# Masked multi-head cross-attention with output projection, residual and layer normalisation

A Trainium2 kernel in raw Bass, and a series of changes to it. Each change is traced through the code, then its result is given.

The kernel handles eight chunks of 512 queries, two per batch, against 64 context keys and 16 heads in two groups `j` of eight heads. TensorE projects queries, keys and values, computes a maximum pass (`max_scores`) and then the shifted scores, the weighted values with their denominators, and the output projection. ScalarE makes the rounded high parts, evacuates queries and takes exponentials; VectorE reduces maxima, divides, adds the residual and takes moments; GpSimd prepares masks, key blocks and most of the normalisation. SP issues the chunk loads, the copies into `q_mask` and the stores. Each engine runs one unrolled stream in which the stages of neighbouring chunks are interleaved, buffers rotate over two to four slots, PSUM banks such as `ps_w[:, 0]` are shared between stages, and counting semaphores order all accesses across engines.

## The inputs

The reference program's inputs, by name, type and shape:

~~~text
x: float32 [4, 1024, 256]
ctx_1024: float32 [4, 64, 256]
mask_BxSxS2_ik1: int32 [4, 1024, 64]
L0_xattn_w_q: float32 [256, 256]
L0_xattn_b_q: float32 [256]
L0_xattn_w_k: float32 [256, 256]
L0_xattn_b_k: float32 [256]
L0_xattn_w_v: float32 [256, 256]
L0_xattn_b_v: float32 [256]
L0_xattn_w_o: float32 [256, 256]
L0_xattn_b_o: float32 [256]
L0_xattn_ln_gamma: float32 [256]
L0_xattn_ln_beta: float32 [256]
~~~

## The kernel

This version passes the check below.

~~~python
from contextlib import ExitStack
import numpy as np
import concourse.bass as bass
from concourse import mybir
F32 = mybir.dt.float32
F32R = mybir.dt.float32r
I32 = mybir.dt.int32
ALU = mybir.AluOpType
ACT = mybir.ActivationFunctionType
AX_X = mybir.AxisListType.X
P = 128
BATCHES, QUERIES, KEYS, D = 4, 1024, 64, 256
HEADS = 16
DK = D // HEADS
CHUNK = 512
TILES = CHUNK // P
PER_BATCH = QUERIES // CHUNK
CHUNKS = BATCHES * PER_BATCH
PAIRS = HEADS // 2
QUADS = 4
PC = D // P
SCALE = float(DK) ** -0.5
BIG = 2.0 ** 100
EPS = 1e-5
NQ, NM = 3, 4
BLOCKS = CHUNK // 32
IDENT, PAIR_BLOCK, HALF_BLOCK = 0, P, P + 2
SELECT = HALF_BLOCK + 4
ONES = SELECT + 4
CONSTS = ONES + 32
def build(nc, xT, x, maskT, ctxT, wq, wk, wv, wo, bias_cols, bias_rows, consts, out):
    with ExitStack() as ctx:
        def sb(name, shape, dt=F32):
            return ctx.enter_context(nc.sbuf_tensor(name, shape, dt))
        def bank(name, n=1):
            return ctx.enter_context(nc.psum_tensor(name, [P, n, 512], F32))
        def sem(name):
            return ctx.enter_context(nc.semaphore(name))
        con = sb("con", [P, CONSTS])
        bcol = sb("bcol", [P, 4])
        brow = sb("brow", [P, 4, D])
        ctx_t = sb("ctx_t", [P, PC, BATCHES + 1, KEYS])
        wq_sb = sb("wq_sb", [P, PC, D])
        wk_sb = sb("wk_sb", [P, PC, D])
        wv_sb = sb("wv_sb", [P, PC, D])
        wo_sb = sb("wo_sb", [P, PC, D])
        wq_h = sb("wq_h", [P, PC, D], F32R)
        wq_l = sb("wq_l", [P, PC, D], F32R)
        both_id = sb("both_id", [P, 2, KEYS], F32R)
        select = sb("select", [P, 2, 2, KEYS], F32R)
        kt = sb("kt", [P, 2, BATCHES, KEYS])
        k_pair = sb("k_pair", [P, BATCHES, 2, 2, KEYS])
        k_half = sb("k_half", [P, 2, 2, 2, 4, KEYS], F32R)
        v_bd = sb("v_bd", [P, BATCHES, PAIRS, 32])
        xt_sb = sb("xt_sb", [P, 2, PC, CHUNK])
        xt_h = sb("xt_h", [P, 2, PC, CHUNK], F32R)
        xt_l = sb("xt_l", [P, 2, PC, CHUNK], F32R)
        m_sb = sb("m_sb", [P, 2, CHUNK], I32)
        mask = sb("mask", [P, NM, CHUNK], F32R)
        q_sb = sb("q_sb", [P, NQ, 2, CHUNK])
        q_mask = sb("q_mask", [P, 2, 2, 2, CHUNK], F32R)
        nmax = sb("nmax", [P, 2, TILES, P])
        neg = sb("neg", [P, 2, CHUNK], F32R)
        probs = sb("probs", [P, 2, QUADS, CHUNK])
        den_t = sb("den_t", [P, BLOCKS, 32])
        rec_t = sb("rec_t", [P, BLOCKS, 2])
        rec = sb("rec", [P, CHUNK])
        cn = sb("cn", [P, 2, 2, CHUNK])
        x_sb = sb("x_sb", [P, 3, TILES, D])
        res = sb("res", [P, 2, TILES, D])
        stat = sb("stat", [P, 2, TILES, 6])
        mv = sb("mv", [P, 2, TILES, 2])
        veps = sb("veps", [P, 2, TILES])
        rstd = sb("rstd", [P, 2, TILES])
        nmean = sb("nmean", [P, 2, TILES])
        shift = sb("shift", [P, 2, TILES])
        half_neg = sb("half_neg", [P, TILES])
        y = sb("y", [P, 2, TILES, D])
        ps_s = bank("ps_s", 4)
        ps_c = bank("ps_c")
        ps_d = bank("ps_d")
        ps_w = bank("ps_w", 2)
        in_con, in_ctx, in_wk, in_wq, in_wv, in_wo, in_rows, in_bias = (sem(n) for n in (
            "in_con", "in_ctx", "in_wk", "in_wq", "in_wv", "in_wo", "in_rows", "in_bias"))
        in_xt = [sem(f"in_xt{i}") for i in range(2)]
        in_mask = [sem(f"in_mask{i}") for i in range(2)]
        in_x = [sem(f"in_x{i}") for i in range(3)]
        k_done, v_done, q_done, max_done, turn_done = (sem(n) for n in (
            "k_done", "v_done", "q_done", "max_done", "turn_done"))
        s_done, pv_done, pd_done, o_done = sem("s_done"), sem("pv_done"), sem("pd_done"), sem("o_done")
        wqh_done, const_done, kid_done, xh_done, qe_done = (sem(n) for n in (
            "wqh_done", "const_done", "kid_done", "xh_done", "qe_done"))
        e_done, neg_done, y_done = sem("e_done"), sem("neg_done"), sem("y_done")
        wql_done, kt_done, vbd_done, nm_done = (sem(n) for n in ("wql_done", "kt_done", "vbd_done", "nm_done"))
        dent_done, rect_done, rec_done, cn_done = (sem(n) for n in ("dent_done", "rect_done", "rec_done", "cn_done"))
        res_done, bn_done, mv_done = sem("res_done"), sem("bn_done"), sem("mv_done")
        last_gam_done, last_bet_done = sem("last_gam_done"), sem("last_bet_done")
        fill_done, khalf_done, kpair_done, xl_done, mask_done, xb_done = (sem(n) for n in (
            "fill_done", "khalf_done", "kpair_done", "xl_done", "mask_done", "xb_done"))
        ln_done, gam_done, bet_done = sem("ln_done"), sem("gam_done"), sem("bet_done")
        mk_in = [sem(f"mk_in{i}") for i in range(2)]
        q_in = [[sem(f"q_in{j}_{i}") for i in range(2)] for j in range(2)]
        stored = [sem(f"stored{i}") for i in range(2)]
        LAST = CHUNKS - 1
        GROUPS = 2 * CHUNKS
        HALVES = 2 * TILES
        def rows(half):
            return slice(64 * half, 64 * half + 64)
        def quad_rows(quad):
            return slice(32 * quad, 32 * quad + 32)
        def query_bank(c, j):
            return ps_s[:, j] if c == 0 else ps_s[:, 0] if (c, j) == (1, 0) else ps_w[:, 0]
        def max_bank(c, i):
            return ps_s[:, 2 + i % 2] if c == 0 else ps_w[:, 1]
        def value_bank(b):
            return (ps_c, ps_d)[b // 2]
        def out_bank(c, i):
            n = 2 * c + i - (2 * LAST - 3)
            return ps_w[:, n % 2 if n >= 0 else 0]
        def y_of(c):
            return xt_sb[:, c % 2].rearrange("p a (t d) -> p (a t) d", d=D) if c == LAST else y[:, c % 2]
        def new_batch(step):
            return step // 2 + 1 if step % 2 == 0 and step // 2 + 1 < BATCHES else None
        block = ctx.enter_context(nc.Block())
        @block.sync
        def _(sp):
            def load_xt(c):
                if c >= 2:
                    sp.wait_ge(xl_done, c - 1)
                    sp.wait_ge(xh_done, c - 1)
                sp.dma_start(xt_sb[:, c % 2], xT[c]).then_inc(in_xt[c % 2], 16)
            def load_mask(c):
                if c >= 2:
                    sp.wait_ge(mask_done, c - 1)
                sp.dma_start(m_sb[:, c % 2], maskT[c].unsqueeze(0).to_broadcast([2, KEYS, CHUNK])
                             ).then_inc(in_mask[c % 2], 16)
            def load_x(c):
                if c >= 3:
                    sp.wait_ge(res_done, 2 * (c - 2))
                sp.dma_start(x_sb[:, c % 3], x[c]).then_inc(in_x[c % 3], 16)
            def copy_mask(c):
                sp.wait_ge(mask_done, c + 1)
                if c >= 2:
                    sp.wait_ge(max_done, HALVES * (c - 1))
                for half in range(2):
                    other = rows(1 - half)
                    sp.dma_start(q_mask[other, c % 2, half].bitcast(F32),
                                 mask[other, c % NM].bitcast(F32).unsqueeze(1).to_broadcast([64, 2, CHUNK])
                                 ).then_inc(mk_in[c % 2], 16)
            def copy_queries(c, j):
                sp.wait_ge(qe_done, 2 * c + j + 1)
                if c >= 2:
                    sp.wait_ge(max_done, HALVES * (c - 1))
                for half in range(2):
                    sp.dma_start(q_mask[rows(half), c % 2, half, j].bitcast(F32), q_sb[rows(half), c % NQ, j]
                                 ).then_inc(q_in[j][c % 2], 16)
            def store(c):
                sp.wait_ge(bet_done, 2 * (c + 1))
                sp.dma_start(out[c], y_of(c)).then_inc(stored[c % 2], 16)
            def store_half(c, i):
                if (c, i) == (LAST - 1, 0):
                    sp.wait_ge(bet_done, 2 * c + 1)
                elif c == LAST - 1:
                    sp.wait_ge(last_bet_done, 1)
                else:
                    sp.wait_ge(last_bet_done, 1 + 2 * (i + 1))
                two = slice(2 * i, 2 * i + 2)
                sp.dma_start(out[c, :, two], y_of(c)[:, two]).then_inc(stored[c % 2], 16)
            sp.dma_start(wq_sb[:], wq).then_inc(in_wq, 16)
            load_xt(0)
            load_mask(0)
            load_xt(1)
            sp.dma_start(wv_sb[:], wv).then_inc(in_wv, 16)
            load_mask(1)
            sp.dma_start(brow[:], bias_rows.to_broadcast([P, 4, D])).then_inc(in_rows, 16)
            copy_mask(0)
            load_mask(2)
            load_xt(2)
            copy_queries(0, 0)
            copy_mask(1)
            copy_queries(0, 1)
            load_xt(3)
            load_mask(3)
            sp.dma_start(wo_sb[:], wo).then_inc(in_wo, 16)
            load_x(0)
            copy_queries(1, 0)
            copy_queries(1, 1)
            load_x(1)
            load_x(2)
            for s in range(CHUNKS):
                if s + 4 < CHUNKS:
                    load_xt(s + 4)
                    load_mask(s + 4)
                if s + 2 < CHUNKS:
                    copy_mask(s + 2)
                if s >= 2 and s + 1 < CHUNKS:
                    load_x(s + 1)
                if s >= 3:
                    store(s - 3)
                if s + 2 < CHUNKS:
                    copy_queries(s + 2, 0)
                    copy_queries(s + 2, 1)
            store(LAST - 2)
            for c, i in ((LAST - 1, 1), (LAST - 1, 0), (LAST, 0), (LAST, 1)):
                store_half(c, i)
            for c in (LAST - 1, LAST):
                sp.wait_ge(stored[c % 2], 16 * (c // 2 + 2))
        @block.tensor
        def _(pe):
            def project_keys():
                pe.wait_ge(in_ctx, 16)
                pe.wait_ge(in_wk, 16)
                for j in range(2):
                    for d in range(PC):
                        mm = pe.matmul(ps_w[:, 1, j * 256:j * 256 + 256], wk_sb[:, d, j * P:(j + 1) * P],
                                       ctx_t[:, d, 0:BATCHES], start=d == 0, stop=d == PC - 1)
                mm.then_inc(k_done, 1)
            def project_values(b):
                if b == 0:
                    pe.wait_ge(in_wv, 16)
                for d in range(PC):
                    mm = pe.matmul(value_bank(b)[:, 0, (b % 2) * 256:(b % 2) * 256 + 256],
                                   ctx_t[:, d, b:b + 2].rearrange("p b k -> p (b k)"), wv_sb[:, d],
                                   start=d == 0, stop=d == PC - 1)
                mm.then_inc(v_done, 1)
            def project_queries(c, j, part=range(PC)):
                if 0 in part:
                    pe.wait_ge(xh_done, c + 1)
                    if (c, j) == (0, 0):
                        pe.wait_ge(wqh_done, 1)
                        pe.wait_ge(wql_done, 1)
                    if (c, j) == (1, 0):
                        pe.wait_ge(qe_done, 1)
                    elif c >= 2 and 2 * c + j < 7:
                        pe.wait_ge(qe_done, 2 * c + j)
                    elif c >= 2:
                        pe.wait_ge(res_done, 2 * c + j - 6)
                    pe.wait_ge(xl_done, c + 1)
                for d in part:
                    for w, a in ((wq_h, xt_h), (wq_l, xt_h), (wq_h, xt_l)):
                        mm = pe.matmul(query_bank(c, j), w[:, d, j * P:(j + 1) * P], a[:, c % 2, d],
                                       start=d == 0 and w is wq_h and a is xt_h,
                                       stop=d == PC - 1 and a is xt_l)
                if PC - 1 in part:
                    mm.then_inc(q_done, 1)
            def max_scores(c, i):
                j, t = divmod(i, TILES)
                b = c // PER_BATCH
                if i == 0:
                    pe.wait_ge(mk_in[c % 2], 16 * 2 * (c // 2 + 1))
                    pe.wait_ge(khalf_done, 4 * (b + 1))
                    pe.wait_ge(kid_done, 2 if b == 0 else 4)
                if t == 0:
                    pe.wait_ge(q_in[j][c % 2], 16 * 2 * (c // 2 + 1))
                if c == 0:
                    if i >= 2:
                        pe.wait_ge(nm_done, i - 1)
                elif i == 0:
                    pe.wait_ge(neg_done, c)
                else:
                    pe.wait_ge(nm_done, HALVES * c + i)
                for half in range(2):
                    mm = pe.matmul(max_bank(c, i)[:, half * 256:half * 256 + 256],
                                   q_mask[:, c % 2, half, j, t * P:(t + 1) * P],
                                   k_half[:, b % 2, half, j].rearrange("p h k -> p (h k)"),
                                   start=True, stop=True)
                mm.then_inc(max_done, 1)
            def turn_max(c):
                pe.wait_ge(nm_done, HALVES * (c + 1))
                if c == 0:
                    pe.wait_ge(in_con, 16)
                    pe.wait_ge(kt_done, 2)
                for t in range(TILES):
                    mm = pe.transpose(ps_w[:, 1, t * P:(t + 1) * P], nmax[:, c % 2, t], con[:, IDENT:IDENT + P])
                mm.then_inc(turn_done, 1)
            def scores(c, j):
                g = 2 * c + j
                b = c // PER_BATCH
                if g == 0:
                    pe.wait_ge(qe_done, 3)
                    pe.wait_ge(nm_done, HALVES)
                    pe.wait_ge(const_done, 2)
                    pe.wait_ge(kpair_done, 2)
                else:
                    pe.wait_ge(qe_done, g + 1)
                    pe.wait_ge(e_done, QUADS * g)
                for quad in range(QUADS):
                    r = quad_rows(quad)
                    pe.matmul(ps_s[:, quad], k_pair[r, b, j].rearrange("p h k -> p (h k)"), q_sb[r, c % NQ, j],
                              start=True, stop=False)
                pe.wait_ge(mask_done, c + 1)
                for quad in range(QUADS):
                    r = rows(quad % 2)
                    pe.matmul(ps_s[:, quad], both_id[r].rearrange("p h k -> p (h k)"), mask[r, c % NM],
                              start=False, stop=False)
                pe.wait_ge(neg_done, c + 1)
                for quad in range(QUADS):
                    r = slice(32 * quad, 32 * quad + 4)
                    pe.matmul(ps_s[:, quad], select[r, j].rearrange("p h k -> p (h k)"), neg[r, c % 2],
                              start=False, stop=True).then_inc(s_done, 1)
            def values(c, j):
                g = 2 * c + j
                b = c // PER_BATCH
                if g == 0:
                    pe.wait_ge(vbd_done, 5)
                else:
                    pe.wait_ge(cn_done, g)
                for quad in range(QUADS):
                    pe.wait_ge(e_done, QUADS * g + quad + 1)
                    mm = pe.matmul(ps_c[quad_rows(quad), 0], v_bd[:, b, QUADS * j + quad], probs[:, g % 2, quad],
                                   start=True, stop=True)
                mm.then_inc(pv_done, 1)
                for quad in range(QUADS):
                    mm = pe.matmul(ps_d[quad_rows(quad), 0], con[:, ONES:ONES + 32], probs[:, g % 2, quad],
                                   start=True, stop=True)
                mm.then_inc(pd_done, 1)
            def output(c, i, t):
                if t == 0:
                    if (c, i) == (0, 0):
                        pe.wait_ge(in_wo, 16)
                    pe.wait_ge(cn_done, 2 * (c + 1))
                    n = 2 * c + i
                    if n + 6 < GROUPS:
                        pe.wait_ge(qe_done, n + 7)
                    elif n < 2 * LAST - 2:
                        pe.wait_ge(res_done, n)
                    elif n == 2 * LAST - 2:
                        pe.wait_ge(neg_done, CHUNKS)
                    else:
                        pe.wait_ge(res_done, n - 1)
                for j in range(PC):
                    mm = pe.matmul(out_bank(c, i)[:, t * 256:t * 256 + 256],
                                   cn[:, c % 2, j, (2 * i + t) * P:(2 * i + t + 1) * P], wo_sb[:, j],
                                   start=j == 0, stop=j == PC - 1)
                if t == 1:
                    mm.then_inc(o_done, 1)
            project_keys()
            project_queries(0, 0)
            project_queries(0, 1)
            project_values(0)
            project_values(1)
            max_scores(0, 0)
            project_values(2)
            max_scores(0, 1)
            project_values(3)
            max_scores(0, 2)
            for j in range(2):
                for d in range(PC):
                    project_queries(1, j, (d,))
                    max_scores(0, 3 + 2 * j + d)
            max_scores(0, 7)
            turn_max(0)
            for s in range(CHUNKS):
                front, ahead = s + 1, s + 2
                scores(s, 0)
                if front < CHUNKS:
                    max_scores(front, 0)
                if s >= 2:
                    output(s - 2, 1, 0)
                if front < CHUNKS:
                    max_scores(front, 1)
                if s >= 2:
                    output(s - 2, 1, 1)
                if front < CHUNKS:
                    max_scores(front, 2)
                if s >= 1:
                    values(s - 1, 1)
                if front < CHUNKS:
                    max_scores(front, 3)
                if ahead < CHUNKS:
                    project_queries(ahead, 0)
                scores(s, 1)
                if front < CHUNKS:
                    max_scores(front, 4)
                if s >= 1:
                    output(s - 1, 0, 0)
                if front < CHUNKS:
                    max_scores(front, 5)
                if s >= 1:
                    output(s - 1, 0, 1)
                if front < CHUNKS:
                    max_scores(front, 6)
                values(s, 0)
                if front < CHUNKS:
                    max_scores(front, 7)
                if ahead < CHUNKS:
                    project_queries(ahead, 1)
                if front < CHUNKS:
                    turn_max(front)
            for t in range(2):
                output(LAST - 1, 1, t)
            values(LAST, 1)
            for i in range(2):
                for t in range(2):
                    output(LAST, i, t)
        @block.scalar
        def _(act):
            def high_x(c):
                act.wait_ge(in_xt[c % 2], 16 * (c // 2 + 1))
                if c >= 2:
                    act.wait_ge(q_done, 2 * (c - 1))
                act.activation(xt_h[:, c % 2], xt_sb[:, c % 2], ACT.Copy).then_inc(xh_done, 1)
            def queries_out(c, j):
                act.wait_ge(q_done, 2 * c + j + 1)
                if c >= NQ:
                    act.wait_ge(s_done, PAIRS * (c - NQ + 1))
                    act.wait_ge(max_done, HALVES * (c - NQ + 1))
                act.activation(q_sb[:, c % NQ, j], query_bank(c, j), ACT.Identity,
                               bias=bcol[:, j:j + 1]).then_inc(qe_done, 1)
            def identity_rows(slot):
                for half in range(2):
                    other = rows(1 - half)
                    act.activation(k_half[other, slot, half].rearrange("p j h k -> p (j h) k"),
                                   con[other, IDENT + 64 * (1 - half):IDENT + 64 * (1 - half) + KEYS].unsqueeze(1)
                                   .to_broadcast([64, 8, KEYS]), ACT.Copy).then_inc(kid_done, 1)
            def exponentials(c, j):
                g = 2 * c + j
                if g >= 2:
                    act.wait_ge(pd_done, g - 1)
                for quad in range(QUADS):
                    act.wait_ge(s_done, QUADS * g + quad + 1)
                    act.activation(probs[:, g % 2, quad], ps_s[:, quad], ACT.Exp).then_inc(e_done, 1)
            def negative_max(c):
                act.wait_ge(turn_done, c + 1)
                if c >= 2:
                    act.wait_ge(s_done, PAIRS * (c - 1))
                act.activation(neg[:, c % 2], ps_w[:, 1], ACT.Copy).then_inc(neg_done, 1)
            def normalised(c, order=range(TILES)):
                act.wait_ge(ln_done, 4 * (c + 1))
                if c >= 2:
                    act.wait_ge(stored[c % 2], 16 * (c // 2))
                for t in order:
                    act.activation(y[:, c % 2, t], res[:, c % 2, t], ACT.Identity, bias=shift[:, c % 2, t:t + 1],
                                   scale=rstd[:, c % 2, t:t + 1]).then_inc(y_done, 1)
            act.dma_start(wk_sb[:], wk).then_inc(in_wk, 16)
            act.dma_start(ctx_t[:], ctxT).then_inc(in_ctx, 16)
            act.dma_start(con[:], consts).then_inc(in_con, 16)
            act.dma_start(bcol[:], bias_cols).then_inc(in_bias, 16)
            act.wait_ge(in_wq, 16)
            act.activation(wq_h[:], wq_sb[:], ACT.Copy).then_inc(wqh_done, 1)
            high_x(0)
            act.wait_ge(in_con, 16)
            identity_rows(0)
            act.wait_ge(in_bias, 16)
            queries_out(0, 0)
            high_x(1)
            queries_out(0, 1)
            for h in range(2):
                act.activation(both_id[rows(h)], con[rows(h), IDENT + 64 * h:IDENT + 64 * h + KEYS].unsqueeze(1)
                               .to_broadcast([64, 2, KEYS]), ACT.Copy).then_inc(const_done, 1)
            act.activation(select[:].rearrange("p j h k -> p (j h) k"),
                           con[:, SELECT:SELECT + 4].unsqueeze(2).to_broadcast([P, 4, KEYS]),
                           ACT.Copy).then_inc(const_done, 1)
            queries_out(1, 0)
            high_x(2)
            queries_out(1, 1)
            negative_max(0)
            for s in range(CHUNKS):
                exponentials(s, 0)
                if s + 3 < CHUNKS:
                    high_x(s + 3)
                if s + 2 < CHUNKS:
                    queries_out(s + 2, 0)
                if s == 0:
                    identity_rows(1)
                if s == LAST:
                    normalised(s - 2)
                exponentials(s, 1)
                if 2 <= s < LAST:
                    normalised(s - 2)
                if s + 2 < CHUNKS:
                    queries_out(s + 2, 1)
                if s + 1 < CHUNKS:
                    negative_max(s + 1)
            normalised(LAST - 1, (2, 3, 0, 1))
        @block.vector
        def _(dve):
            def low_x(c):
                dve.wait_ge(xh_done, c + 1)
                dve.tensor_tensor(xt_l[:, c % 2], xt_sb[:, c % 2], xt_h[:, c % 2].bitcast(F32),
                                  ALU.subtract).then_inc(xl_done, 1)
            def first_half_keys():
                dve.wait_ge(kt_done, 2)
                for j in range(2):
                    for half in range(2):
                        r = rows(half)
                        dve.tensor_tensor(k_half[r, 0, half, j],
                                          kt[r, j, 0].unsqueeze(1).to_broadcast([64, 4, KEYS]),
                                          con[r, HALF_BLOCK:HALF_BLOCK + 4].unsqueeze(2).to_broadcast([64, 4, KEYS]),
                                          ALU.mult).then_inc(khalf_done, 1)
            def maxima(c, i):
                j, t = divmod(i, TILES)
                dve.wait_ge(max_done, HALVES * c + i + 1)
                if c >= 2:
                    dve.wait_ge(turn_done, c - 1)
                elif (c, i) == (0, 0):
                    dve.wait_ge(fill_done, 1)
                dve.tensor_reduce(nmax[:, c % 2, t].rearrange("p (q r) -> p q r", r=32)[:, :, 2 * j:2 * j + 2],
                                  max_bank(c, i).rearrange("p (q h k) -> p q h k", h=2, k=KEYS),
                                  AX_X, ALU.max, negate=True).then_inc(nm_done, 1)
            def value_blocks():
                dve.wait_ge(v_done, BATCHES)
                dve.wait_ge(fill_done, 3)
                dve.wait_ge(in_rows, 16)
                for h, b, n, first in ((0, 0, 2, 0), (0, 2, 2, 2), (1, 0, 2, 1), (1, 2, 1, 3), (1, 3, 1, 0)):
                    r, e = rows(h), slice(16 * h, 16 * h + 16)
                    dve.tensor_tensor(
                        v_bd[r, first:first + n, :, e],
                        value_bank(b)[r, 0].rearrange("k (b p e) -> k b p e", b=2, e=32)[:, b % 2:b % 2 + n, :, e],
                        brow[r, 0].rearrange("k (p e) -> k p e", e=32)[:, :, e].unsqueeze(1)
                        .to_broadcast([64, n, PAIRS, 16]), ALU.add).then_inc(vbd_done, 1)
            def divide(c, j):
                g = 2 * c + j
                dve.wait_ge(pd_done, g + 1)
                dve.transpose(den_t[:].rearrange("p b r -> p (b r)"), ps_d[:, 0]).then_inc(dent_done, 1)
                dve.wait_ge(dent_done, g + 1)
                dve.reciprocal(rec_t[:], den_t[:, :, 0:2]).then_inc(rect_done, 1)
                dve.wait_ge(rect_done, g + 1)
                if g >= 1:
                    dve.wait_ge(cn_done, g)
                dve.transpose(rec[:], rec_t[:].rearrange("p b h -> p (b h)").unsqueeze(2)
                              .to_broadcast([P, 2 * BLOCKS, DK])).then_inc(rec_done, 1)
                dve.wait_ge(rec_done, g + 1)
                dve.wait_ge(pv_done, g + 1)
                if c >= 2:
                    dve.wait_ge(o_done, 2 * (c - 1))
                dve.tensor_tensor(cn[:, c % 2, j], ps_c[:, 0], rec[:], ALU.mult).then_inc(cn_done, 1)
            def residual(c, i):
                dve.wait_ge(o_done, 2 * c + i + 1)
                dve.wait_ge(xb_done, c + 1)
                if c >= 2:
                    dve.wait_ge(y_done, TILES * (c - 1))
                two = slice(2 * i, 2 * i + 2)
                dve.tensor_tensor(res[:, c % 2, two], out_bank(c, i).rearrange("p (t d) -> p t d", t=2),
                                  x_sb[:, c % 3, two], ALU.add).then_inc(res_done, 1)
            def moments(c, i):
                n = 2 * c + i + 1
                dve.wait_ge(res_done, n)
                if c >= 2:
                    dve.wait_ge(ln_done, 4 * (c - 1))
                for t in (2 * i, 2 * i + 1):
                    dve.bn_stats(stat[:, c % 2, t], res[:, c % 2, t]).then_inc(bn_done, 1)
                dve.wait_ge(bn_done, 2 * n)
                for t in (2 * i, 2 * i + 1):
                    dve.bn_aggr(mv[:, c % 2, t], stat[:, c % 2, t]).then_inc(mv_done, 1)
            def affine():
                c, two = LAST - 1, slice(2, 4)
                dve.wait_ge(y_done, TILES * c + 2)
                dve.tensor_tensor(y[:, c % 2, two], y[:, c % 2, two], brow[:, 2].unsqueeze(1).to_broadcast([P, 2, D]),
                                  ALU.mult).then_inc(last_gam_done, 1)
                dve.wait_ge(last_gam_done, 1)
                dve.tensor_tensor(y[:, c % 2, two], y[:, c % 2, two], brow[:, 3].unsqueeze(1).to_broadcast([P, 2, D]),
                                  ALU.add).then_inc(last_bet_done, 1)
            def centred(i):
                c = LAST
                dve.wait_ge(mv_done, TILES * c + 2 * i + 2)
                for t in (2 * i, 2 * i + 1):
                    dve.scalar_tensor_tensor(y_of(c)[:, t], res[:, c % 2, t], mv[:, c % 2, t, 0:1], brow[:, 2],
                                             ALU.subtract, ALU.mult).then_inc(last_gam_done, 1)
            def scaled(i):
                c = LAST
                dve.wait_ge(ln_done, 4 * c + 2 * (i + 1))
                dve.wait_ge(last_gam_done, 1 + 2 * (i + 1))
                for t in (2 * i, 2 * i + 1):
                    dve.scalar_tensor_tensor(y_of(c)[:, t], y_of(c)[:, t], rstd[:, c % 2, t:t + 1], brow[:, 3],
                                             ALU.mult, ALU.add).then_inc(last_bet_done, 1)
            dve.wait_ge(wqh_done, 1)
            dve.tensor_tensor(wq_l[:], wq_sb[:], wq_h[:].bitcast(F32), ALU.subtract).then_inc(wql_done, 1)
            low_x(0)
            dve.wait_ge(k_done, 1)
            dve.wait_ge(in_con, 16)
            dve.wait_ge(in_bias, 16)
            for j in range(2):
                dve.tensor_scalar(kt[:, j], ps_w[:, 1, j * 256:j * 256 + 256].rearrange("p (b k) -> p b k", k=KEYS),
                                  bcol[:, 2 + j:3 + j], SCALE, ALU.add, ALU.mult).then_inc(kt_done, 1)
            first_half_keys()
            low_x(1)
            for i in range(HALVES):
                maxima(0, i)
            value_blocks()
            for s in range(CHUNKS):
                front = s + 1
                if front < CHUNKS:
                    maxima(front, 0)
                    maxima(front, 1)
                if s >= 2:
                    residual(s - 2, 1)
                if front < CHUNKS:
                    maxima(front, 2)
                if s >= 2:
                    moments(s - 2, 1)
                if front < CHUNKS:
                    maxima(front, 3)
                if s >= 1:
                    divide(s - 1, 1)
                if front < CHUNKS:
                    maxima(front, 4)
                    maxima(front, 5)
                if s >= 1:
                    residual(s - 1, 0)
                if front < CHUNKS:
                    maxima(front, 6)
                if s >= 1:
                    moments(s - 1, 0)
                if front < CHUNKS:
                    maxima(front, 7)
                divide(s, 0)
            residual(LAST - 1, 1)
            moments(LAST - 1, 1)
            divide(LAST, 1)
            affine()
            dve.wait_ge(xl_done, CHUNKS)
            residual(LAST, 0)
            moments(LAST, 0)
            centred(0)
            residual(LAST, 1)
            moments(LAST, 1)
            scaled(0)
            centred(1)
            scaled(1)
        @block.gpsimd
        def _(pool):
            def low_x(c):
                pool.wait_ge(xh_done, c + 1)
                pool.wait_ge(xl_done, c)
                pool.wait_ge(q_done, 2 * (c - 1))
                pool.tensor_tensor(xt_l[:, c % 2], xt_sb[:, c % 2], xt_h[:, c % 2].bitcast(F32),
                                   ALU.subtract).then_inc(xl_done, 1)
            def mask_values(c):
                pool.wait_ge(in_mask[c % 2], 16 * (c // 2 + 1))
                if c >= NM:
                    pool.wait_ge(s_done, PAIRS * (c - NM + 1))
                    pool.wait_ge(max_done, HALVES * (c - NM + 1))
                pool.tensor_scalar(mask[:, c % NM], m_sb[:, c % 2], 0.0, -BIG,
                                   ALU.is_equal, ALU.mult).then_inc(mask_done, 1)
            def half_keys(b):
                if b >= 2:
                    pool.wait_ge(max_done, HALVES * PER_BATCH * (b - 1))
                pool.wait_ge(xl_done, 2 * b + 1)
                for half in range(2):
                    r = rows(half)
                    pool.wait_ge(khalf_done, 4 * b + 2 * half)
                    for j in range(2):
                        pool.tensor_tensor(k_half[r, b % 2, half, j],
                                           kt[r, j, b].unsqueeze(1).to_broadcast([64, 4, KEYS]),
                                           con[r, HALF_BLOCK:HALF_BLOCK + 4].unsqueeze(2).to_broadcast([64, 4, KEYS]),
                                           ALU.mult).then_inc(khalf_done, 1)
                pool.wait_ge(khalf_done, 4 * (b + 1))
            def pair_keys(j):
                pool.tensor_tensor(k_pair[:, :, j], kt[:, j].unsqueeze(2).to_broadcast([P, BATCHES, 2, KEYS]),
                                   con[:, PAIR_BLOCK:PAIR_BLOCK + 2].unsqueeze(1).unsqueeze(3)
                                   .to_broadcast([P, BATCHES, 2, KEYS]), ALU.mult).then_inc(kpair_done, 1)
            def with_bias(c):
                pool.wait_ge(in_x[c % 3], 16 * (c // 3 + 1))
                pool.tensor_tensor(x_sb[:, c % 3], x_sb[:, c % 3],
                                   brow[:, 1].unsqueeze(1).to_broadcast([P, TILES, D]), ALU.add).then_inc(xb_done, 1)
            def deviations(c):
                i = c % 2
                pool.wait_ge(mv_done, TILES * (c + 1))
                if c >= 2:
                    pool.wait_ge(y_done, TILES * (c - 1))
                pool.tensor_scalar(veps[:, i], mv[:, i, :, 1], EPS, 1.0, ALU.add, ALU.mult).then_inc(ln_done, 1)
                pool.tensor_scalar(nmean[:, i], mv[:, i, :, 0], -1.0, 0.0, ALU.mult, ALU.add).then_inc(ln_done, 1)
                pool.wait_ge(ln_done, 4 * c + 2)
                pool.tensor_tensor(rstd[:, i], veps[:, i], half_neg[:], ALU.pow).then_inc(ln_done, 1)
                pool.wait_ge(ln_done, 4 * c + 3)
                pool.tensor_tensor(shift[:, i], nmean[:, i], rstd[:, i], ALU.mult).then_inc(ln_done, 1)
            def last_deviations(k):
                c, two = LAST, slice(2 * k, 2 * k + 2)
                i = c % 2
                pool.wait_ge(mv_done, TILES * c + 2 * k + 2)
                pool.tensor_scalar(veps[:, i, two], mv[:, i, two, 1], EPS, 1.0, ALU.add, ALU.mult).then_inc(ln_done, 1)
                pool.wait_ge(ln_done, 4 * c + 2 * k + 1)
                pool.tensor_tensor(rstd[:, i, two], veps[:, i, two], half_neg[:, two], ALU.pow).then_inc(ln_done, 1)
            def affine(c, i):
                two = slice(2 * i, 2 * i + 2)
                pool.wait_ge(y_done, TILES * (c + 1) if c == LAST - 1 else TILES * c + 2 * i + 2)
                pool.tensor_tensor(y[:, c % 2, two], y[:, c % 2, two], brow[:, 2].unsqueeze(1).to_broadcast([P, 2, D]),
                                   ALU.mult).then_inc(gam_done, 1)
                pool.wait_ge(gam_done, 2 * c + i + 1)
                pool.tensor_tensor(y[:, c % 2, two], y[:, c % 2, two], brow[:, 3].unsqueeze(1).to_broadcast([P, 2, D]),
                                   ALU.add).then_inc(bet_done, 1)
            pool.memset(nmax[:], 0.0).then_inc(fill_done, 1)
            pool.memset(v_bd[:], 0.0).then_inc(fill_done, 1)
            pool.memset(half_neg[:], -0.5).then_inc(fill_done, 1)
            mask_values(0)
            mask_values(1)
            pool.wait_ge(in_con, 16)
            pool.wait_ge(kt_done, 2)
            pair_keys(0)
            pair_keys(1)
            mask_values(2)
            low_x(2)
            pool.wait_ge(in_rows, 16)
            pool.wait_ge(fill_done, 3)
            for s in range(CHUNKS):
                if s >= 3:
                    affine(s - 3, 0)
                    affine(s - 3, 1)
                if s + 3 < CHUNKS:
                    low_x(s + 3)
                if new_batch(s):
                    half_keys(new_batch(s))
                if s >= 2:
                    deviations(s - 2)
                with_bias(s)
                if s + 3 < CHUNKS:
                    mask_values(s + 3)
            affine(LAST - 2, 0)
            affine(LAST - 2, 1)
            deviations(LAST - 1)
            affine(LAST - 1, 0)
            last_deviations(0)
            last_deviations(1)
def kernel(x, ctx_1024, mask_BxSxS2_ik1, L0_xattn_w_q, L0_xattn_b_q, L0_xattn_w_k, L0_xattn_b_k, L0_xattn_w_v,
           L0_xattn_b_v, L0_xattn_w_o, L0_xattn_b_o, L0_xattn_ln_gamma, L0_xattn_ln_beta):
    import concourse.bacc as bacc
    from concourse.bass_utils import run_bass_kernel_spmd
    x, ctx, mask = (np.asarray(a) for a in (x, ctx_1024, mask_BxSxS2_ik1))
    def weight(w):
        return np.ascontiguousarray(np.asarray(w).T.reshape(PC, P, D).transpose(1, 0, 2))
    chunks = x.reshape(CHUNKS, CHUNK, D)
    consts = np.zeros((P, CONSTS), np.float32)
    row = np.arange(P)
    consts[row, IDENT + row] = 1
    for h in range(2):
        consts[row, PAIR_BLOCK + h] = row % 32 // DK == h
    consts[row, HALF_BLOCK + row % 64 // DK] = 1
    consts[row, ONES + row // 64] = 1
    for j in range(2):
        for h in range(2):
            for quad in range(QUADS):
                consts[32 * quad + 2 * j + h, SELECT + 2 * j + h] = 1
    arrays = {
        "xT": np.ascontiguousarray(chunks.transpose(0, 2, 1).reshape(CHUNKS, PC, P, CHUNK).transpose(0, 2, 1, 3)),
        "x": np.ascontiguousarray(chunks.reshape(CHUNKS, TILES, P, D).transpose(0, 2, 1, 3)),
        "maskT": np.ascontiguousarray(mask.reshape(CHUNKS, CHUNK, KEYS).transpose(0, 2, 1)),
        "ctxT": np.ascontiguousarray(
            ctx[[*range(BATCHES), 0]].transpose(2, 0, 1).reshape(PC, P, BATCHES + 1, KEYS).transpose(1, 0, 2, 3)),
        "wq": weight(L0_xattn_w_q), "wk": weight(L0_xattn_w_k),
        "wv": weight(L0_xattn_w_v), "wo": weight(L0_xattn_w_o),
        "bias_cols": np.ascontiguousarray(np.concatenate(
            [np.asarray(b).reshape(PC, P).T for b in (L0_xattn_b_q, L0_xattn_b_k)], axis=1)),
        "bias_rows": np.stack([np.asarray(b) for b in (
            L0_xattn_b_v, L0_xattn_b_o, L0_xattn_ln_gamma, L0_xattn_ln_beta)])[None],
        "consts": consts,
    }
    nc = bacc.Bacc("TRN2", target_bir_lowering=False, num_devices=1)
    args = [nc.dram_tensor(n, a.shape, mybir.dt.from_np(a.dtype), kind="ExternalInput").ap()
            for n, a in arrays.items()]
    out = nc.dram_tensor("out", (CHUNKS, P, TILES, D), F32, kind="ExternalOutput").ap()
    build(nc, *args, out)
    r = run_bass_kernel_spmd(nc, [arrays], core_ids=[0])
    return r.results[0]["out"].transpose(0, 2, 1, 3).reshape(BATCHES, QUERIES, D)
~~~

## The check

Each version is built for the chip and then run in the instruction-level simulator with its race detector on. The run must end, and the outputs must be finite and agree with the reference within bounds. A version can fail by a data race (a PSUM bank conflict among them), a semaphore race, a deadlock, NaN or inf, wrong values, a read of memory that it has not written, or a refusal by the build. The simulator fills memory that was never written with NaN and refuses most reads of bytes that still belong to an earlier tile.

## Change 1, to the kernel above

~~~diff
--- before.py
+++ after.py
@@ -27,7 +27,8 @@
 IDENT, PAIR_BLOCK, HALF_BLOCK = 0, P, P + 2
 SELECT = HALF_BLOCK + 4
 ONES = SELECT + 4
-CONSTS = ONES + 32
+KEY_ROWS = ONES + 32
+CONSTS = KEY_ROWS + 2 * KEYS
 def build(nc, xT, x, maskT, ctxT, wq, wk, wv, wo, bias_cols, bias_rows, consts, out):
     with ExitStack() as ctx:
         def sb(name, shape, dt=F32):
@@ -46,7 +47,7 @@
         wo_sb = sb("wo_sb", [P, PC, D])
         wq_h = sb("wq_h", [P, PC, D], F32R)
         wq_l = sb("wq_l", [P, PC, D], F32R)
-        both_id = sb("both_id", [P, 2, KEYS], F32R)
+        key_rows = sb("key_rows", [P, 2, 2, KEYS], F32R)
         select = sb("select", [P, 2, 2, KEYS], F32R)
         kt = sb("kt", [P, 2, BATCHES, KEYS])
         k_pair = sb("k_pair", [P, BATCHES, 2, 2, KEYS])
@@ -55,8 +56,8 @@
         xt_sb = sb("xt_sb", [P, 2, PC, CHUNK])
         xt_h = sb("xt_h", [P, 2, PC, CHUNK], F32R)
         xt_l = sb("xt_l", [P, 2, PC, CHUNK], F32R)
-        m_sb = sb("m_sb", [P, 2, CHUNK], I32)
-        mask = sb("mask", [P, NM, CHUNK], F32R)
+        m_sb = sb("m_sb", [P, 2, 2, CHUNK], I32)
+        mask = sb("mask", [P, NM, 2, CHUNK], F32R)
         q_sb = sb("q_sb", [P, NQ, 2, CHUNK])
         q_mask = sb("q_mask", [P, 2, 2, 2, CHUNK], F32R)
         nmax = sb("nmax", [P, 2, TILES, P])
@@ -132,8 +133,9 @@
             def load_mask(c):
                 if c >= 2:
                     sp.wait_ge(mask_done, c - 1)
-                sp.dma_start(m_sb[:, c % 2], maskT[c].unsqueeze(0).to_broadcast([2, KEYS, CHUNK])
-                             ).then_inc(in_mask[c % 2], 16)
+                for a in range(2):
+                    sp.dma_start(m_sb[:, c % 2, a], maskT[c, 32 * a:32 * a + 32].unsqueeze(0)
+                                 .to_broadcast([QUADS, 32, CHUNK])).then_inc(in_mask[c % 2], 16)
             def load_x(c):
                 if c >= 3:
                     sp.wait_ge(res_done, 2 * (c - 2))
@@ -142,10 +144,10 @@
                 sp.wait_ge(mask_done, c + 1)
                 if c >= 2:
                     sp.wait_ge(max_done, HALVES * (c - 1))
-                for half in range(2):
-                    other = rows(1 - half)
-                    sp.dma_start(q_mask[other, c % 2, half].bitcast(F32),
-                                 mask[other, c % NM].bitcast(F32).unsqueeze(1).to_broadcast([64, 2, CHUNK])
+                for quad in range(QUADS):
+                    r = quad_rows(quad)
+                    sp.dma_start(q_mask[r, c % 2, 1 - quad // 2].bitcast(F32),
+                                 mask[r, c % NM, quad % 2].bitcast(F32).unsqueeze(1).to_broadcast([32, 2, CHUNK])
                                  ).then_inc(mk_in[c % 2], 16)
             def copy_queries(c, j):
                 sp.wait_ge(qe_done, 2 * c + j + 1)
@@ -247,7 +249,7 @@
                 j, t = divmod(i, TILES)
                 b = c // PER_BATCH
                 if i == 0:
-                    pe.wait_ge(mk_in[c % 2], 16 * 2 * (c // 2 + 1))
+                    pe.wait_ge(mk_in[c % 2], 16 * QUADS * (c // 2 + 1))
                     pe.wait_ge(khalf_done, 4 * (b + 1))
                     pe.wait_ge(kid_done, 2 if b == 0 else 4)
                 if t == 0:
@@ -289,10 +291,11 @@
                     pe.matmul(ps_s[:, quad], k_pair[r, b, j].rearrange("p h k -> p (h k)"), q_sb[r, c % NQ, j],
                               start=True, stop=False)
                 pe.wait_ge(mask_done, c + 1)
-                for quad in range(QUADS):
-                    r = rows(quad % 2)
-                    pe.matmul(ps_s[:, quad], both_id[r].rearrange("p h k -> p (h k)"), mask[r, c % NM],
-                              start=False, stop=False)
+                for a in range(2):
+                    for quad in range(QUADS):
+                        r = quad_rows(quad)
+                        pe.matmul(ps_s[:, quad], key_rows[r, a].rearrange("p h k -> p (h k)"), mask[r, c % NM, a],
+                                  start=False, stop=False)
                 pe.wait_ge(neg_done, c + 1)
                 for quad in range(QUADS):
                     r = slice(32 * quad, 32 * quad + 4)
@@ -445,9 +448,8 @@
             queries_out(0, 0)
             high_x(1)
             queries_out(0, 1)
-            for h in range(2):
-                act.activation(both_id[rows(h)], con[rows(h), IDENT + 64 * h:IDENT + 64 * h + KEYS].unsqueeze(1)
-                               .to_broadcast([64, 2, KEYS]), ACT.Copy).then_inc(const_done, 1)
+            act.activation(key_rows[:], con[:, KEY_ROWS:KEY_ROWS + 2 * KEYS].rearrange("p (a k) -> p a k", a=2)
+                           .unsqueeze(2).to_broadcast([P, 2, 2, KEYS]), ACT.Copy).then_inc(const_done, 1)
             act.activation(select[:].rearrange("p j h k -> p (j h) k"),
                            con[:, SELECT:SELECT + 4].unsqueeze(2).to_broadcast([P, 4, KEYS]),
                            ACT.Copy).then_inc(const_done, 1)
@@ -627,7 +629,7 @@
                 pool.tensor_tensor(xt_l[:, c % 2], xt_sb[:, c % 2], xt_h[:, c % 2].bitcast(F32),
                                    ALU.subtract).then_inc(xl_done, 1)
             def mask_values(c):
-                pool.wait_ge(in_mask[c % 2], 16 * (c // 2 + 1))
+                pool.wait_ge(in_mask[c % 2], 32 * (c // 2 + 1))
                 if c >= NM:
                     pool.wait_ge(s_done, PAIRS * (c - NM + 1))
                     pool.wait_ge(max_done, HALVES * (c - NM + 1))
@@ -727,6 +729,8 @@
         consts[row, PAIR_BLOCK + h] = row % 32 // DK == h
     consts[row, HALF_BLOCK + row % 64 // DK] = 1
     consts[row, ONES + row // 64] = 1
+    for a in range(2):
+        consts[row, KEY_ROWS + KEYS * a + 32 * a + row % 32] = 1
     for j in range(2):
         for h in range(2):
             for quad in range(QUADS):
~~~

The change stores each mask chunk as two 32-key slices repeated in every quadrant, replaces `both_id` with `key_rows`, and rescales the related DMA counts. Two things are to be checked: whether `key_rows` and the copies into `q_mask` match each mask row to its own key, and whether the waits on `in_mask`, `mk_in` and `const_done` cover every write they guard.

`load_mask` puts `maskT[c, 32 * a:32 * a + 32]` into every quadrant, so partition 32·quad + r of `mask[:, c % NM, a]` stands for key 32a + r. The new constant gives `key_rows[row, a, h]` its single one at key 32a + `row % 32`, for both `h`. The matmuls with `a` = 0 and 1 therefore add keys 0–31 and 32–63 once each to `ps_s[:, quad]`. In `k_half`, `identity_rows` expects key p % 64 on row p of the half without queries. Row p = 32·quad + r goes to half `1 - quad // 2` from slice `quad % 2`, which is key 32·(quad % 2) + r = p % 64. Every row meets its key.

A load adds 2 × 16 = 32 to `in_mask[c % 2]`, and `mask_values` waits for `32 * (c // 2 + 1)`; load c + 2 first waits for `mask_done` c + 1. `copy_mask` adds 4 × 16 = 64 and the wait asks `16 * QUADS * (c // 2 + 1)`; copy c + 2 first waits for all eight `max_scores` of chunk c. `const_done` gets one increment from `key_rows` and one from `select`, and `scores(0, 0)` waits for both. All writes are covered.

Verdict: it passes the check.

Result: the version passed the check.

## Change 2, to the kernel above

~~~diff
--- before.py
+++ after.py
@@ -302,7 +302,7 @@
                 g = 2 * c + j
                 b = c // PER_BATCH
                 if g == 0:
-                    pe.wait_ge(vbd_done, 5)
+                    pe.wait_ge(vbd_done, 4)
                 else:
                     pe.wait_ge(cn_done, g)
                 for quad in range(QUADS):
~~~

The change lowers the count of `vbd_done` that `values` awaits for the first group from five to four. Two things are to be checked: whether the fifth add of `value_blocks`, which fills rows 64 to 127 of batch 0 in `v_bd`, finishes before `values(0, 0)` reads them, and whether the `nm_done` waits of `max_scores(1, i)` are met only after that add.

`value_blocks` issues five adds, each with `.then_inc(vbd_done, 1)`. The fifth, `(1, 3, 1, 0)`, writes rows 64 to 127 of batch 0 in `v_bd` and reads `ps_d`. `values(0, 0)` reads `v_bd[:, 0, quad]` over all 128 rows and later overwrites `ps_d`. A count of four is met by the first four adds, so the order for the fifth has to come from another wait.

On VectorE, `value_blocks()` stands before the loop, and `maxima(1, 0)` to `maxima(1, 5)` follow it. On TensorE, step s = 0 issues `max_scores(1, 6)` before `values(0, 0)`, and that call waits for `nm_done` at `HALVES * c + i` = 14: eight from chunk 0 and six from chunk 1. The fourteenth is `maxima(1, 5)`, six instructions after the fifth add. The Trainium skill's PSUM page calls VectorE's queue strict FIFO and says that an increment attached to an engine instruction fires on its completion, so a wait for the increment of the later `maxima(1, 5)` also covers the fifth add. The add has therefore read `ps_d` and written `v_bd` before `values(0, 0)` starts.

Verdict: it passes the check.

Result: the version passed the check.

## Change 3, to the kernel above

~~~diff
--- before.py
+++ after.py
@@ -220,7 +220,7 @@
                     pe.wait_ge(in_wv, 16)
                 for d in range(PC):
                     mm = pe.matmul(value_bank(b)[:, 0, (b % 2) * 256:(b % 2) * 256 + 256],
-                                   ctx_t[:, d, b:b + 2].rearrange("p b k -> p (b k)"), wv_sb[:, d],
+                                   ctx_t[:, d, b].unsqueeze(1).to_broadcast([P, 2, KEYS]), wv_sb[:, d],
                                    start=d == 0, stop=d == PC - 1)
                 mm.then_inc(v_done, 1)
             def project_queries(c, j, part=range(PC)):
~~~

The change makes the stationary operand in `project_values` batch `b` twice instead of batches `b` and `b + 1`. Two things are to be checked: whether the repeated view of `ctx_t` supplies 128 stationary columns in half-then-key order, and whether rows 64 to 127 of `value_bank(b)` hold the batch under which `value_blocks` writes them into `v_bd`.

`ctx_t` is `[P, PC, BATCHES + 1, KEYS]`, so `ctx_t[:, d, b]` is 64 contiguous elements per partition. `.unsqueeze(1).to_broadcast([P, 2, KEYS])` puts a dimension of count 2 and step 0 in front of the keys' count 64 and step 1. That names 2 × 64 = 128 columns in half-then-key order, but two free dimensions merge into one only when the outer step equals 64 × 1, and here it is 0. The old operand had an outer step of 64 and merged to 128 columns of step 1. A matmul's stationary operand may have just one free dimension beside the partitions, so the build refuses the `pe.matmul` of `project_values(0)` at `d` = 0.

Rows 64 to 127 carry a second fault. `value_blocks` writes them by the tuples `(1, 0, 2, 1)`, `(1, 2, 1, 3)` and `(1, 3, 1, 0)`, so the upper rows from `project_values(0)` to `project_values(3)` go to batches 1, 2, 3 and 0. They would hold batches 0 to 3, giving the odd heads another batch's values. That would show only in a run, and the build stops first.

Verdict: the build refuses it.

Result: the version was refused by the build.

~~~text
AssertionError: matmul: the stationary operand (lhsT) lowers to [[640, 128], [0, 2], [1, 64]], which must be a [K, M] pattern with exactly one free dimension (got 3 dims including the partition dim); slice or rearrange lhsT so its free dims merge (the compiler back end: "RHS AP can only have one free dimension")
  line 752, in kernel: build(nc, *args, out)
  line 208, in build: @block.tensor
  line 340, in _: project_values(0)
  line 222, in project_values: mm = pe.matmul(value_bank(b)[:, 0, (b % 2) * 256:(b % 2) * 256 + 256],
~~~
